# Transformer block: causal attention with layer norms and gated feed-forward network

A Trainium2 kernel in raw Bass, and a series of changes to it. Each change is traced through the code, then its result is given.

The kernel takes 16 quarters of 256 rows through layer norm and Q/K/V, 16 units of four heads through causal attention, and the quarters again through output projection and feed-forward. Body `t` runs unit `t`'s scores, the row maxima of unit `t + 1`, the front work of quarter `t + 6` and the back work of quarter `t - 4`. The sync engine issues every DMA: `store_qk` writes a quarter to `qk_dram`, `stack` loads the next unit into `Qs` and `Ks`, and `maxima_rows` adds its negated maxima. The tensor engine multiplies, scalar evaluates exponentials and high parts, vector handles low parts and reductions, and gpsimd masks diagonal blocks and computes rstd. Counting semaphores order all of it; `exp_done` and `pv_done` start at 2 through vector memsets.

## The inputs

The reference program's inputs, by name, type and shape:

~~~text
L0_attn_x: float32 [4, 1024, 256]
L0_attn_Wq: float32 [256, 256]
L0_attn_Wk: float32 [256, 256]
L0_attn_Wv: float32 [256, 256]
L0_attn_Wo: float32 [256, 256]
L0_attn_bo: float32 [256]
L0_ffn_W1: float32 [1024, 256]
L0_ffn_W2: float32 [256, 1024]
L0_ffn_W3: float32 [1024, 256]
~~~

## The kernel

This version passes the check below.

~~~python
from contextlib import ExitStack
import concourse.bass as bass
from concourse import mybir
F32 = mybir.dt.float32
F32R = mybir.dt.float32r
BF16 = mybir.dt.bfloat16
ALU = mybir.AluOpType
ACT = mybir.ActivationFunctionType
AX = mybir.AxisListType
P = 128
B, S, D, H = 4, 1024, 256, 1024
HEADS, DH = 16, 16
HG = 4
KC = D // P
QT = 256
NQ = B * S // QT
NT = B * HEADS // HG
EPS = 1e-5
SCALE = 0.25
NEG = -1e30
CH = 512
STEPS = [(c, kb) for c in range(S // CH) for kb in range(4 * c + 4)]
PIECES = [(p, i, r) for p in range(2) for i in range(S // P) for r in range(1 if i < 4 else 2)]
NS, NM = len(STEPS), len(PIECES)
M_AT = [0, 3, 3, 3, 3, 3, 3, 2, 2, 2, 0, 0]
M_FROM = [sum(M_AT[:s]) for s in range(NS)]
NF = H // P
X_USE = {
    (1, 1): ("attn", 0), (3, 0): ("lnT", 0), (4, 0): ("ln2T", 0), (4, 1): ("qk", 0), (5, 0): ("ffn", 0),
    (5, 1): ("qk", 1), (6, 0): ("v", 0), (6, 1): ("ffn", 1), (7, 0): ("ffn", 2), (7, 1): ("ffn", 3),
    (8, 0): ("ffn", 4), (8, 1): ("ffn", 5), (9, 0): ("ffn", 6), (9, 1): ("ffn", 7), (10, 0): ("maxT", 0),
    (11, 0): ("down", 0),
}
FRONT_USES = [("lnT", 0), ("qk", 0), ("qk", 1), ("v", 0)]
def uses_of(front, maxima, back):
    kinds = {"lnT": front, "qk": front, "v": front, "maxT": maxima,
             "attn": back, "ln2T": back, "ffn": back, "down": back}
    return [X_USE[k] for k in sorted(X_USE) if kinds[X_USE[k][0]]]
def diagonal(s):
    c, kb = STEPS[s]
    return kb >= 4 * c
def span(s):
    c, kb = STEPS[s]
    q0 = max(CH * c, P * kb)
    return q0, CH * (c + 1) - q0
def piece(k):
    p, i, r = PIECES[k]
    k0 = 512 * r
    w = min(512, P * (i + 1) - k0)
    return p, i, r, k0, w, k0 + w == P * (i + 1)
def block(nc, x, wqT, wkT, wvT, woT, bo, w1T, w3T, w2T, had, ident, upper, out):
    ctx = ExitStack()
    with ctx:
        def sb(name, shape, dt=F32):
            return ctx.enter_context(nc.sbuf_tensor(name, shape, dt))
        def sem(name):
            return ctx.enter_context(nc.semaphore(name))
        qk_dram = nc.dram_tensor("qk_scratch", [B, 2, HEADS, 2, DH, S], F32).ap()
        o_dram = nc.dram_tensor("o_scratch", [NQ, D, QT], F32).ap()
        identF = sb("identF", [P, P])
        hadF = sb("hadF", [P, P])
        upF = sb("upF", [P, P])
        identB = sb("identB", [P, P], BF16)
        maskB = sb("maskB", [P, P], BF16)
        mhalf = sb("mhalf", [P, 2])
        wqk = [sb(f"wqk_{n}", [P, KC, 2 * D], F32R) for n in ("hi", "lo")]
        wv = [sb(f"wv_{n}", [P, KC, D], F32R) for n in ("hi", "lo")]
        wo = sb("wo", [P, KC, D])
        bo_row = sb("bo_row", [1, D])
        bo_r = [sb(f"bo_{n}", [1, D], F32R) for n in ("hi", "lo")]
        ones = sb("ones", [1, P], F32R)
        w13 = [sb(f"w13_{n}", [P, 2, KC, H], F32R) for n in ("hi", "lo")]
        w2 = [sb(f"w2_{n}", [P, NF, D], F32R) for n in ("hi", "lo")]
        spare = sb("spare", [P, 2])
        spare_p = sb("spare_p", [P, NS + 1])
        xa = sb("xa", [P, 2, D])
        xn = sb("xn", [P, 2, D])
        xT = [sb(f"xT_{n}", [P, KC, QT], F32R) for n in ("hi", "lo")]
        qk = [sb(f"qk_{n}", [P, 4, QT], F32R) for n in ("hi", "lo")]
        v_all = sb("v_all", [P, 2 * S // P, D])
        Qs = [sb(f"Qs{i}", [P, 2, S], F32R) for i in range(2)]
        Ks = [sb(f"Ks{i}", [P, 2, S], F32R) for i in range(2)]
        Vg = [sb(f"Vg{i}", [P, S // P, HG, 32]) for i in range(2)]
        Pt = sb("Pt", [P, 2, HG, CH])
        m0 = sb("m0", [P, HG, 8])
        m1 = sb("m1", [P, HG, 4])
        mrow = [sb(f"mrow_{n}", [32, P], F32R) for n in ("hi", "lo")]
        den = sb("den", [P, CH])
        rec = sb("rec", [P, CH])
        On = sb("On", [P, 2, CH])
        work = sb("work", [P, 8, 512])
        xc, oc, an, x1, xn2, yo = (work[:, i, :].rearrange("p (j d) -> p j d", j=2) for i in range(6))
        th = work[:, 6, :].rearrange("p (j d) -> p j d", j=2)
        hf = work[:, 7, :].rearrange("p (j d) -> p j d", j=2)
        hw = sb("hw", [P, QT])
        nT = [sb(f"nT_{n}", [P, KC, QT], F32R) for n in ("hi", "lo")]
        hh = [sb(f"hh_{n}", [P, NF, QT], F32R) for n in ("hi", "lo")]
        st6 = sb("st6", [P, 4, 2, 6])
        mv = sb("mv", [P, 4, 2, 2])
        ve = sb("ve", [P, 4, 2])
        rs = sb("rs", [P, 4, 2])
        nmr = sb("nmr", [P, 4, 2])
        raw = Pt[:].rearrange("p a h q -> p (a h q)")
        flat = work[:].rearrange("p a q -> p (a q)")
        raw_q, raw_k, raw_v = (raw[:, i * 512:(i + 1) * 512].rearrange("p (k n) -> p k n", k=KC) for i in range(3))
        raw_w2 = raw[:, 2048:4096].rearrange("p (c n) -> p c n", c=NF)
        had_a = flat[:, 0:2048].rearrange("p (c n) -> p c n", c=NF)
        had_b = flat[:, 2048:4096].rearrange("p (c n) -> p c n", c=NF)
        raw_w13 = flat.rearrange("p (m k n) -> p m k n", m=2, k=KC)
        Sp = ctx.enter_context(nc.psum_tensor("Sp", [P, 4, 512], F32))
        Mp = ctx.enter_context(nc.psum_tensor("Mp", [P, 2, 512], F32))
        Vp = ctx.enter_context(nc.psum_tensor("Vp", [P, 512], F32))
        Xp = ctx.enter_context(nc.psum_tensor("Xp", [P, 512], F32))
        X2 = Xp[:, :].rearrange("p (j d) -> p j d", j=2)
        consts_in = sem("consts_in")
        proj_in = sem("proj_in")
        w2_in = sem("w2_in")
        w13_in = sem("w13_in")
        small_set = sem("small_set")
        spare_set = sem("spare_set")
        bf_set = sem("bf_set")
        hi_set = sem("hi_set")
        lo_set = sem("lo_set")
        had_done = sem("had_done")
        had_out = sem("had_out")
        fly = sem("fly")
        w2_hi = sem("w2_hi")
        w2_set = sem("w2_set")
        w13_hi = sem("w13_hi")
        w13_set = sem("w13_set")
        xa_in = sem("xa_in")
        a_st, a_mv, a_ve, a_rs, a_xn = (sem(n) for n in ("a_st", "a_mv", "a_ve", "a_rs", "a_xn"))
        a_T, a_hi, a_lo = sem("a_T"), sem("a_hi"), sem("a_lo")
        a_qk, a_qkhi, a_qklo = sem("a_qk"), sem("a_qkhi"), sem("a_qklo")
        qk_out = sem("qk_out")
        a_v, a_vout = sem("a_v"), sem("a_vout")
        stacked = sem("stacked")
        vg_set = sem("vg_set")
        m_full, m_red = sem("m_full"), sem("m_red")
        m_all, m_T, m_hi, m_lo = sem("m_all"), sem("m_T"), sem("m_hi"), sem("m_lo")
        mrow_in = sem("mrow_in")
        s_full, exp_done = sem("s_full"), sem("exp_done")
        p_masked = sem("p_masked")
        pv_done = sem("pv_done")
        n_den, n_rec, n_out = sem("n_den"), sem("n_rec"), sem("n_out")
        o_out = [sem(f"o_out{c}") for c in range(2)]
        xc_in, oc_in = sem("xc_in"), sem("oc_in")
        c_attn, c_down = sem("c_attn"), sem("c_down")
        c_st, c_mv, c_ve, c_rs = (sem(n) for n in ("c_st", "c_mv", "c_ve", "c_rs"))
        c_nmr = sem("c_nmr")
        c_an, c_x1, c_xn2 = sem("c_an"), sem("c_x1"), sem("c_xn2")
        c_T, c_hi, c_lo = sem("c_T"), sem("c_hi"), sem("c_lo")
        f_gu, f_th, f_w, f_h, f_hi, f_lo = (sem(n) for n in ("f_gu", "f_th", "f_w", "f_h", "f_hi", "f_lo"))
        c_yn, c_y, y_out = sem("c_yn"), sem("c_y"), sem("y_out")
        x_rows = x.rearrange("b (q j p) d -> (b q) p j d", j=2, p=P)
        out_rows = out.rearrange("b (q j p) d -> (b q) p j d", j=2, p=P)
        blk = ctx.enter_context(nc.Block())
        @blk.sync
        def _(sp):
            def load_xa(a, first=False):
                if not first:
                    sp.wait_ge(a_xn, a)
                sp.dma_start(xa[:], x_rows[a]).then_inc(xa_in, 16)
            def store_qk(a):
                sp.wait_ge(a_qkhi, 2 * a + 2)
                sp.wait_ge(a_qklo, 2 * a + 2)
                bb, q0 = a // 4, (a % 4) * QT
                for m in range(4):
                    for half in range(2):
                        sp.dma_start(qk_dram[bb, m // 2, 8 * (m % 2):8 * (m % 2) + 8, half, :, bass.ds(q0, QT)],
                                     qk[half][:, m, :].bitcast(F32)).then_inc(qk_out, 16)
            def stack(t, par, quarters, first=False):
                bb, h0 = t // 4, (t % 4) * HG
                if quarters:
                    sp.wait_ge(qk_out, 128 * quarters)
                if first:
                    sp.wait_ge(small_set, 1)
                else:
                    sp.wait_ge(s_full, 2 * NS * (t - 1))
                for h in range(HG):
                    row, p = 64 * (h % 2), h // 2
                    both = lambda n: qk_dram[bb, n, h0 + h].rearrange("a r t -> (a r) t")
                    high = lambda n: qk_dram[bb, n, h0 + h, 0]
                    sp.dma_start(Qs[par][row:row + 32, p, :].bitcast(F32), both(0)).then_inc(stacked, 16)
                    sp.dma_start(Qs[par][row + 32:row + 48, p, :].bitcast(F32), high(0)).then_inc(stacked, 16)
                    sp.dma_start(Ks[par][row:row + 16, p, :].bitcast(F32), high(1)).then_inc(stacked, 16)
                    sp.dma_start(Ks[par][row + 16:row + 48, p, :].bitcast(F32), both(1)).then_inc(stacked, 16)
            def maxima_rows(t, par, front=False):
                sp.wait_ge(m_hi, t + 1)
                sp.wait_ge(m_lo, t + 1)
                for h in range(HG):
                    for half in range(2):
                        row = 64 * (h % 2) + 48 + half
                        if front and h == 3 and half == 1:
                            sp.wait_ge(qk_out, 128 * (t + 6))
                        sp.dma_start(Qs[par][row:row + 1, h // 2, :].bitcast(F32),
                                     mrow[half][8 * h:8 * h + 8, :].bitcast(F32)).then_inc(mrow_in, 16)
            def store_o(t, c):
                sp.wait_ge(n_out, 2 * t + c + 1)
                bb, g = t // 4, t % 4
                for h in range(HG):
                    sp.dma_start(o_dram[bass.ds(4 * bb + 2 * c, 2), bass.ds(64 * g + DH * h, DH), :]
                                 .rearrange("q r t -> r q t"),
                                 On[32 * h:32 * h + DH, c, :].rearrange("p (q t) -> p q t", q=2))\
                      .then_inc(o_out[c], 16)
            def load_back(c, units_stored):
                sp.wait_ge(c_x1, c)
                sp.dma_start(xc, x_rows[c]).then_inc(xc_in, 16)
                for o in o_out:
                    sp.wait_ge(o, 64 * units_stored)
                sp.wait_ge(c_attn, c)
                sp.dma_start(oc, o_dram[c].rearrange("(k p) t -> p k t", p=P)).then_inc(oc_in, 16)
            def store_y(c):
                sp.wait_ge(c_y, c + 1)
                sp.dma_start(out_rows[c], yo).then_inc(y_out, 16)
            def body(t, par, maxima, front, back):
                if maxima:
                    stack(t + 1, (par + 1) % 2, None if front else NQ)
                if front:
                    load_xa(t + 6)
                if back:
                    load_back(t - 4, t)
                store_o(t, 0)
                if front:
                    store_qk(t + 6)
                if maxima:
                    maxima_rows(t + 1, (par + 1) % 2, front)
                store_o(t, 1)
                if back:
                    store_y(t - 4)
            sp.dma_start(xa[:], x_rows[0]).then_inc(xa_in, 16)
            for dst, src in ((raw_q, wqT), (raw_k, wkT), (raw_v, wvT)):
                sp.dma_start(dst, src.rearrange("(k p) n -> p k n", p=P)).then_inc(proj_in, 16)
            for dst, src in ((identF[:], ident), (hadF[:], had), (upF[:], upper),
                             (wo[:], woT.rearrange("(k p) n -> p k n", p=P)), (bo_row[:], bo.rearrange("(o n) -> o n", o=1))):
                sp.dma_start(dst, src).then_inc(consts_in, 16)
            sp.dma_start(raw_w2, w2T.rearrange("(c p) n -> p c n", p=P)).then_inc(w2_in, 16)
            store_qk(0)
            with sp.Fori(1, 6) as a:
                load_xa(a)
                store_qk(a)
            stack(0, 0, 6, first=True)
            maxima_rows(0, 0)
            sp.wait_ge(w2_set, 1)
            for m, src in enumerate((w1T, w3T)):
                sp.dma_start(raw_w13[:, m], src.rearrange("(k p) n -> p k n", p=P)).then_inc(w13_in, 16)
            with sp.Fori(0, 2) as i:
                for par in range(2):
                    body(2 * i + par, par, True, True, False)
            sp.wait_ge(w13_set, 1)
            with sp.Fori(2, 5) as i:
                for par in range(2):
                    body(2 * i + par, par, True, True, True)
            with sp.Fori(5, 7) as i:
                for par in range(2):
                    body(2 * i + par, par, True, False, True)
            body(14, 0, True, False, True)
            body(15, 1, False, False, True)
            with sp.Fori(NQ - 4, NQ) as c:
                load_back(c, NT)
                store_y(c)
            sp.wait_ge(y_out, 16 * NQ)
            sp.wait_ge(qk_out, 16 * 8 * NQ)
            for o in o_out:
                sp.wait_ge(o, 64 * NT)
        @blk.tensor
        def _(pe):
            def split_products(dst, left, right, lcols, rcols, k_chunks):
                n = 0
                for lh, rh in ((0, 0), (0, 1), (1, 0)):
                    for k in range(k_chunks):
                        mm = nc.tensor.matmul(dst, left[lh][:, k, lcols], right[rh][:, k, rcols],
                                              start=(n == 0), stop=(n == 3 * k_chunks - 1))
                        n += 1
                return mm
            def x_read(kind, j, a, t, c):
                done, count = {"lnT": (a_lo, lambda: a + 1), "qk": (a_qklo, lambda: 2 * a + j + 1),
                               "v": (a_vout, lambda: a + 1), "maxT": (m_lo, lambda: t + 1),
                               "attn": (c_an, lambda: c + 1), "ln2T": (c_lo, lambda: c + 1),
                               "ffn": (f_h, lambda: 8 * c + j + 1), "down": (c_yn, lambda: c + 1)}[kind]
                pe.wait_ge(done, count())
            def x_use(kind, j, a, t, c):
                if kind == "lnT":
                    pe.wait_ge(a_xn, a + 1)
                    for k in range(KC):
                        for i in range(2):
                            mm = nc.tensor.transpose(Xp[:, k * QT + i * P:k * QT + (i + 1) * P],
                                                     xn[:, i, k * P:(k + 1) * P], identF[:])
                    mm.then_inc(a_T, 1)
                elif kind == "qk":
                    pe.wait_ge(a_hi, a + 1)
                    pe.wait_ge(a_lo, a + 1)
                    for i in range(2):
                        m = 2 * j + i
                        mm = split_products(Xp[:, i * QT:(i + 1) * QT], wqk, xT, slice(m * P, (m + 1) * P),
                                            slice(0, QT), KC)
                    mm.then_inc(a_qk, 1)
                elif kind == "v":
                    for i in range(2):
                        mm = split_products(Xp[:, i * D:(i + 1) * D], xT, wv, slice(i * P, (i + 1) * P),
                                            slice(0, D), KC)
                    mm.then_inc(a_v, 1)
                elif kind == "maxT":
                    pe.wait_ge(m_all, t + 1)
                    nc.tensor.transpose(Xp[0:32, 0:P], m0[:].rearrange("p h i -> p (h i)"), identF[:])\
                      .then_inc(m_T, 1)
                elif kind == "attn":
                    pe.wait_ge(oc_in, 16 * (c + 1))
                    for i in range(2):
                        dst = Xp[:, i * D:(i + 1) * D]
                        for k in range(KC):
                            nc.tensor.matmul(dst, oc[:, k, i * P:(i + 1) * P], wo[:, k, :], start=(k == 0), stop=False)
                        for half in range(2):
                            mm = nc.tensor.matmul(dst, ones[0:1, :], bo_r[half][0:1, :], start=False, stop=(half == 1))
                    mm.then_inc(c_attn, 1)
                elif kind == "ln2T":
                    pe.wait_ge(c_xn2, c + 1)
                    for k in range(KC):
                        for i in range(2):
                            mm = nc.tensor.transpose(Xp[:, k * QT + i * P:k * QT + (i + 1) * P],
                                                     xn2[:, i, k * P:(k + 1) * P], identF[:])
                    mm.then_inc(c_T, 1)
                elif kind == "ffn":
                    if j == 0:
                        pe.wait_ge(c_hi, c + 1)
                        pe.wait_ge(c_lo, c + 1)
                    for m in range(2):
                        w = [w13[h][:, m] for h in range(2)]
                        mm = split_products(Xp[:, m * QT:(m + 1) * QT], w, nT, slice(j * P, (j + 1) * P),
                                            slice(0, QT), KC)
                    mm.then_inc(f_gu, 1)
                elif kind == "down":
                    pe.wait_ge(f_hi, 8 * c + 8)
                    pe.wait_ge(f_lo, 8 * c + 8)
                    for i in range(2):
                        mm = split_products(Xp[:, i * D:(i + 1) * D], hh, w2, slice(i * P, (i + 1) * P),
                                            slice(0, D), NF)
                    mm.then_inc(c_down, 1)
            def max_piece(t, par, k):
                p, i, r, k0, w, diag = piece(k)
                if k == 0:
                    pe.wait_ge(stacked, 256 * (t + 1))
                pe.wait_ge(m_red, NM * t + k)
                for half in range(2):
                    lo = 64 * half
                    mm = nc.tensor.matmul(Mp[:, half, 0:w], Qs[par][lo:lo + 48, p, i * P:(i + 1) * P],
                                          Ks[par][lo:lo + 48, p, k0:k0 + w], start=True, stop=not diag)
                if diag:
                    for half in range(2):
                        mm = nc.tensor.matmul(Mp[:, half, w - P:w], identB[:], maskB[:], start=False, stop=True)
                mm.then_inc(m_full, 1)
            def scores(t, par, s, p):
                c, kb = STEPS[s]
                q0, n = span(s)
                if s == 0 and p == 0:
                    pe.wait_ge(mrow_in, 128 * (t + 1))
                pe.wait_ge(exp_done, 2 * NS * t + 2 * s + p + 1)
                for half in range(2):
                    lo = 64 * half
                    mm = nc.tensor.matmul(Sp[:, 2 * p + half, 0:n], Ks[par][lo:lo + 50, p, kb * P:(kb + 1) * P],
                                          Qs[par][lo:lo + 50, p, q0:q0 + n], start=True, stop=True)
                mm.then_inc(s_full, 1)
            def pv(t, par, s):
                c, kb = STEPS[s]
                q0, n = span(s)
                if s == 0:
                    pe.wait_ge(vg_set, t + 1)
                if kb == 0:
                    pe.wait_ge(n_out, 2 * t + c)
                if diagonal(s):
                    pe.wait_ge(p_masked, 8 * t + 4 * c + kb - 4 * c + 1)
                else:
                    pe.wait_ge(exp_done, 2 * NS * t + 2 * s + 4)
                for h in range(HG):
                    mm = nc.tensor.matmul(Vp[32 * h:32 * h + 32, CH - n:CH], Vg[par][:, kb, h, :],
                                          Pt[:, s % 2, h, 0:n], start=(kb == 0), stop=(kb == 4 * c + 3))
                mm.then_inc(pv_done, 1)
            def body(t, par, second, maxima, front, back):
                used = uses_of(front, maxima, back)
                before = None
                for s in range(NS):
                    m = list(range(M_FROM[s], M_FROM[s] + M_AT[s])) if maxima else []
                    for place in range(2):
                        if len(m) > place:
                            max_piece(t + 1, (par + 1) % 2, m[place])
                        if second:
                            scores(t, par, s, place)
                        u = X_USE.get((s, place))
                        if u in used:
                            if before:
                                x_read(*before, t + 6, t + 1, t - 4)
                            else:
                                if second:
                                    pe.wait_ge(m_lo, t + 1)
                                if back:
                                    pe.wait_ge(c_yn, t - 4)
                            x_use(*u, t + 6, t + 1, t - 4)
                            before = u
                    if len(m) > 2:
                        max_piece(t + 1, (par + 1) % 2, m[2])
                    if second and s:
                        pv(t, par, s - 1)
                if second:
                    pv(t, par, NS - 1)
            pe.wait_ge(consts_in, 16 * 5)
            pe.wait_ge(hi_set, 4)
            pe.wait_ge(lo_set, 4)
            pe.wait_ge(small_set, 1)
            with pe.Fori(0, 6) as a:
                pe.wait_ge(a_vout, a)
                for n, u in enumerate(FRONT_USES):
                    if n:
                        x_read(*FRONT_USES[n - 1], a, None, None)
                    x_use(*u, a, None, None)
            pe.wait_ge(bf_set, 2)
            for k in range(NM):
                max_piece(0, 0, k)
            pe.wait_ge(a_vout, 6)
            x_use("maxT", 0, None, 0, None)
            pe.wait_ge(w2_in, 16)
            for c in range(NF):
                mm = nc.tensor.matmul(Sp[:, c // 2, (c % 2) * D:(c % 2 + 1) * D], hadF[:], raw_w2[:, c, :],
                                      start=True, stop=True)
            mm.then_inc(had_done, 1)
            pe.wait_ge(had_out, 1)
            with pe.Fori(0, 2) as i:
                for par in range(2):
                    body(2 * i + par, par, True, True, True, False)
            pe.wait_ge(w13_set, 1)
            with pe.Fori(2, 5) as i:
                for par in range(2):
                    body(2 * i + par, par, True, True, True, True)
            with pe.Fori(5, 7) as i:
                for par in range(2):
                    body(2 * i + par, par, True, True, False, True)
            body(14, 0, True, True, False, True)
            body(15, 1, True, False, False, True)
            with pe.Fori(16, 20) as t:
                body(t, 0, False, False, False, True)
        @blk.scalar
        def _(act):
            def copy(dst, src, **kw):
                return nc.scalar.activation(dst, src, ACT.Copy, **kw)
            def x_reader(kind, j, a, t, c, reused=True):
                if kind == "lnT":
                    act.wait_ge(a_T, a + 1)
                    act.wait_ge(a_v, a)
                    copy(xT[0][:].rearrange("p k t -> p (k t)"), Xp[:, :]).then_inc(a_hi, 1)
                elif kind == "qk":
                    act.wait_ge(a_qk, 2 * a + j + 1)
                    act.wait_ge(qk_out, 128 * a)
                    copy(qk[0][:, 2 * j:2 * j + 2, :], X2).then_inc(a_qkhi, 1)
                elif kind == "v":
                    act.wait_ge(a_v, a + 1)
                    if reused:
                        act.wait_ge(vg_set, a - 4)
                    copy(v_all[:, bass.ds(2 * (a % 8), 2), :], X2).then_inc(a_vout, 1)
                elif kind == "maxT":
                    act.wait_ge(m_T, t + 1)
                    act.wait_ge(mrow_in, 128 * t)
                    copy(mrow[0][:], Xp[0:32, 0:P]).then_inc(m_hi, 1)
                elif kind == "ln2T":
                    act.wait_ge(c_T, c + 1)
                    act.wait_ge(f_gu, 8 * c)
                    copy(nT[0][:].rearrange("p k t -> p (k t)"), Xp[:, :]).then_inc(c_hi, 1)
                elif kind == "ffn":
                    act.wait_ge(f_gu, 8 * c + j + 1)
                    nc.scalar.activation(th[:, j % 2, :], Xp[:, 0:QT], ACT.Tanh, scale=0.5).then_inc(f_th, 1)
                    if j:
                        hidden_hi(c, j - 1)
            def hidden_hi(c, j):
                act.wait_ge(f_h, 8 * c + j + 1)
                act.wait_ge(c_down, c)
                copy(hh[0][:, j, :], hf[:, j % 2, :]).then_inc(f_hi, 1)
            def normalise(c, which):
                act.wait_ge(c_nmr, 2 * c + which + 1)
                if which == 0:
                    act.wait_ge(c_x1, c)
                else:
                    act.wait_ge(c_y, c)
                n = 1 + 2 * which
                dst = an if which == 0 else yn
                for i in range(2):
                    last = nc.scalar.activation(dst[:, i, :], X2[:, i, :], ACT.Identity, bias=nmr[:, n, i:i + 1],
                                                scale=rs[:, n, i:i + 1])
                last.then_inc(c_an if which == 0 else c_yn, 1)
            def exps(t, s, p):
                _, n = span(s)
                act.wait_ge(s_full, 2 * NS * t + 2 * s + p + 1)
                act.wait_ge(pv_done, NS * t + s + 1)
                nc.scalar.activation(Pt[:, s % 2, 2 * p:2 * p + 2, 0:n], Sp[:, 2 * p:2 * p + 2, 0:n], ACT.Exp,
                                     scale=SCALE).then_inc(exp_done, 1)
            yn = an
            def body(t, second, maxima, front, back):
                used = uses_of(front, maxima, back)
                for s in range(NS):
                    if back and s == 10:
                        hidden_hi(t - 4, 7)
                    for place in range(2):
                        if second:
                            exps(t, s, place)
                        u = X_USE.get((s, place))
                        if u in used:
                            x_reader(*u, t + 6, t + 1, t - 4)
                    if back and s == 2:
                        normalise(t - 4, 0)
                    if back and s == 11:
                        normalise(t - 4, 1)
            act.wait_ge(proj_in, 48)
            copy(wqk[0][:, :, 0:D], raw_q).then_inc(hi_set, 1)
            copy(wqk[0][:, :, D:2 * D], raw_k).then_inc(hi_set, 1)
            copy(wv[0][:], raw_v).then_inc(hi_set, 1)
            act.wait_ge(consts_in, 16 * 5)
            copy(bo_r[0][:], bo_row[:]).then_inc(hi_set, 1)
            with act.Fori(0, 6) as a:
                for u in FRONT_USES:
                    x_reader(*u, a, None, None, reused=False)
            x_reader("maxT", 0, None, 0, None)
            act.wait_ge(had_done, 1)
            copy(flat[:, 0:2048], Sp[:].rearrange("p b n -> p (b n)"), scale=1.0 / 64).then_inc(had_out, 1)
            act.wait_ge(fly, 12)
            copy(w2[0][:], had_b).then_inc(w2_hi, 1)
            with act.Fori(0, 2) as i:
                for par in range(2):
                    body(2 * i + par, True, True, True, False)
            act.wait_ge(w13_in, 32)
            copy(w13[0][:], raw_w13).then_inc(w13_hi, 1)
            with act.Fori(2, 5) as i:
                for par in range(2):
                    body(2 * i + par, True, True, True, True)
            with act.Fori(5, 7) as i:
                for par in range(2):
                    body(2 * i + par, True, True, False, True)
            body(14, True, True, False, True)
            body(15, True, False, False, True)
            with act.Fori(16, 20) as t:
                body(t, False, False, False, True)
        @blk.vector
        def _(dve):
            def minus_hi(dst, src, hi):
                return nc.vector.tensor_tensor(dst, src, hi.bitcast(F32), ALU.subtract)
            def stats(n, src, k, s_st, s_mv, s_ve):
                for i in range(2):
                    last = nc.vector.bn_stats(st6[:, n, i, :], src[:, i, :])
                last.then_inc(s_st, 1)
                dve.wait_ge(s_st, k + 1)
                nc.vector.memset(spare[0:1, 0:1], 0.0)
                for i in range(2):
                    last = nc.vector.bn_aggr(mv[:, n, i, :], st6[:, n, i, :])
                last.then_inc(s_mv, 1)
                dve.wait_ge(s_mv, k + 1)
                nc.vector.tensor_scalar(ve[:, n, :], mv[:, n, :, 1], EPS, None, ALU.add).then_inc(s_ve, 1)
            def apply_ln(n, dst, src, done):
                for i in range(2):
                    last = nc.vector.tensor_scalar(dst[:, i, :], src[:, i, :], mv[:, n, i, 0:1], rs[:, n, i:i + 1],
                                                   ALU.subtract, ALU.mult)
                last.then_inc(done, 1)
            def front_stats(a):
                dve.wait_ge(xa_in, 16 * (a + 1))
                stats(0, xa, a, a_st, a_mv, a_ve)
            def front_ln(a):
                dve.wait_ge(a_rs, a + 1)
                dve.wait_ge(a_T, a)
                apply_ln(0, xn, xa, a_xn)
            def shift(n, c, which):
                dve.wait_ge(c_rs, 3 * c + n)
                nc.vector.scalar_tensor_tensor(nmr[:, n, :], mv[:, n, :, 0], -1.0, rs[:, n, :], ALU.mult, ALU.mult)\
                  .then_inc(c_nmr, 1)
            def back_ln2(c):
                dve.wait_ge(c_rs, 3 * c + 2)
                dve.wait_ge(c_T, c)
                apply_ln(2, xn2, x1, c_xn2)
            def x_reader(kind, j, a, t, c):
                if kind == "lnT":
                    dve.wait_ge(a_hi, a + 1)
                    minus_hi(xT[1][:].rearrange("p k t -> p (k t)"), Xp[:, :], xT[0][:].rearrange("p k t -> p (k t)"))\
                        .then_inc(a_lo, 1)
                elif kind == "qk":
                    dve.wait_ge(a_qkhi, 2 * a + j + 1)
                    minus_hi(qk[1][:, 2 * j:2 * j + 2, :], X2, qk[0][:, 2 * j:2 * j + 2, :])\
                        .then_inc(a_qklo, 1)
                elif kind == "maxT":
                    dve.wait_ge(m_hi, t + 1)
                    minus_hi(mrow[1][:], Xp[0:32, 0:P], mrow[0][:]).then_inc(m_lo, 1)
                elif kind == "ln2T":
                    dve.wait_ge(c_hi, c + 1)
                    minus_hi(nT[1][:].rearrange("p k t -> p (k t)"), Xp[:, :], nT[0][:].rearrange("p k t -> p (k t)"))\
                        .then_inc(c_lo, 1)
                elif kind == "ffn":
                    dve.wait_ge(f_th, 8 * c + j + 1)
                    nc.vector.scalar_tensor_tensor(hw[:], th[:, j % 2, :], 1.0, Xp[:, 0:QT], ALU.add, ALU.mult)\
                      .then_inc(f_w, 1)
                    dve.wait_ge(f_w, 8 * c + j + 1)
                    if j >= 2:
                        dve.wait_ge(f_lo, 8 * c + j - 1)
                    else:
                        dve.wait_ge(f_lo, 8 * c)
                    nc.vector.tensor_tensor(hf[:, j % 2, :], hw[:], Xp[:, QT:2 * QT], ALU.mult)\
                      .then_inc(f_h, 1)
            def reduce_piece(t, k):
                p, i, r, k0, w, diag = piece(k)
                if k == 0:
                    dve.wait_ge(m_T, t)
                dve.wait_ge(m_full, NM * t + k + 1)
                dst = m0[:, 2 * p:2 * p + 2, i] if r == 0 else m1[:, 2 * p:2 * p + 2, i - 4]
                nc.vector.tensor_reduce(dst, Mp[:, :, 0:w], AX.X, ALU.max, negate=True).then_inc(m_red, 1)
            def join_maxima(t):
                dve.wait_ge(m_red, NM * (t + 1))
                nc.vector.tensor_tensor(m0[:, :, 4:8], m0[:, :, 4:8], m1[:], ALU.min).then_inc(m_all, 1)
            def normalise_o(t, c):
                dve.wait_ge(pv_done, NS * t + 4 + 8 * c + 2)
                nc.vector.memset(spare[0:1, 0:1], 0.0)
                nc.vector.stream_shuffle(den[:], Vp[:, :], [16] * 32).then_inc(n_den, 1)
                dve.wait_ge(n_den, 2 * t + c + 1)
                nc.vector.reciprocal(rec[:], den[:]).then_inc(n_rec, 1)
                dve.wait_ge(n_rec, 2 * t + c + 1)
                dve.wait_ge(o_out[c], 64 * t)
                nc.vector.tensor_tensor(On[:, c, :], Vp[:, :], rec[:], ALU.mult).then_inc(n_out, 1)
            def body(t, second, maxima, front, back):
                used = uses_of(front, maxima, back)
                for s in range(NS):
                    m = list(range(M_FROM[s], M_FROM[s] + M_AT[s])) if maxima else []
                    if back and s == 2:
                        dve.wait_ge(c_attn, t - 4 + 1)
                        stats(1, X2, 3 * (t - 4), c_st, c_mv, c_ve)
                    if back and s == 3:
                        dve.wait_ge(c_x1, t - 4 + 1)
                        stats(2, x1, 3 * (t - 4) + 1, c_st, c_mv, c_ve)
                    if front and s == 1:
                        front_stats(t + 6)
                    for place in range(2):
                        if len(m) > place:
                            reduce_piece(t + 1, m[place])
                        if place == 0 and back and s == 2:
                            shift(1, t - 4, 0)
                        u = X_USE.get((s, place))
                        if u in used:
                            x_reader(*u, t + 6, t + 1, t - 4)
                    if len(m) > 2:
                        reduce_piece(t + 1, m[2])
                    if front and s == 2:
                        front_ln(t + 6)
                    if back and s == 3:
                        back_ln2(t - 4)
                    if maxima and s == 9:
                        join_maxima(t + 1)
                    if second and s == 4:
                        normalise_o(t, 0)
                    if back and s == 11:
                        dve.wait_ge(c_down, t - 4 + 1)
                        stats(3, X2, 3 * (t - 4) + 2, c_st, c_mv, c_ve)
                        shift(3, t - 4, 1)
                if second:
                    normalise_o(t, 1)
            nc.vector.memset(mhalf[:], -0.5)
            nc.vector.memset(ones[:].bitcast(F32), 1.0)
            for i in range(2):
                nc.vector.memset(Ks[i][32:64, :, :].bitcast(F32), 1.0)
                nc.vector.memset(Ks[i][96:128, :, :].bitcast(F32), 1.0)
                nc.vector.memset(Vg[i][:, :, :, DH:32], 1.0)
            nc.vector.memset(spare[:, 0:1], 0.0).then_inc(exp_done, 2)
            nc.vector.memset(spare[:, 1:2], 0.0).then_inc(pv_done, 2)
            nc.vector.memset(den[:, 0:2], 0.0).then_inc(small_set, 1)
            dve.wait_ge(proj_in, 48)
            for n, (dst, src, hi) in enumerate(((wqk[1][:, :, 0:D], raw_q, wqk[0][:, :, 0:D]),
                                                (wqk[1][:, :, D:2 * D], raw_k, wqk[0][:, :, D:2 * D]),
                                                (wv[1][:], raw_v, wv[0][:]),
                                                (bo_r[1][:], bo_row[:], bo_r[0][:]))):
                dve.wait_ge(hi_set, n + 1)
                minus_hi(dst, src, hi).then_inc(lo_set, 1)
            nc.vector.tensor_copy(identB[:], identF[:]).then_inc(bf_set, 1)
            nc.vector.tensor_scalar(maskB[:], upF[:], NEG, None, ALU.mult).then_inc(bf_set, 1)
            with dve.Fori(0, 6) as a:
                front_stats(a)
                front_ln(a)
                for u in FRONT_USES:
                    x_reader(*u, a, None, None)
            for k in range(NM):
                reduce_piece(0, k)
            join_maxima(0)
            x_reader("maxT", 0, None, 0, None)
            with dve.Fori(0, 2) as i:
                for par in range(2):
                    body(2 * i + par, True, True, True, False)
            with dve.Fori(2, 5) as i:
                for par in range(2):
                    body(2 * i + par, True, True, True, True)
            with dve.Fori(5, 7) as i:
                for par in range(2):
                    body(2 * i + par, True, True, False, True)
            body(14, True, True, False, True)
            body(15, True, False, False, True)
            with dve.Fori(16, 20) as t:
                body(t, False, False, False, True)
        @blk.gpsimd
        def _(pool):
            def rstd(n, s_ve, s_rs, k):
                pool.wait_ge(s_ve, k + 1)
                nc.gpsimd.tensor_tensor(rs[:, n, :], ve[:, n, :], mhalf[:], ALU.pow).then_inc(s_rs, 1)
            def place_v(t, par, quarters):
                pool.wait_ge(a_vout, quarters)
                if not isinstance(t, int):
                    pool.wait_ge(pv_done, NS * (t - 1) + 2)
                src = v_all[:, bass.ds(8 * ((t // 4) % 2), 8), bass.ds(64 * (t % 4), 64)]\
                    .rearrange("p k (h d) -> p k h d", h=HG)
                nc.gpsimd.tensor_copy(Vg[par][:, :, :, 0:DH], src).then_inc(vg_set, 1)
            def mask(t, s):
                pool.wait_ge(exp_done, 2 * NS * t + 2 * s + 4)
                nc.gpsimd.tensor_tensor(spare_p[0:1, s + 1:s + 2], spare_p[0:1, 0:1], spare_p[0:1, 0:1], ALU.add)
                v = Pt[:, s % 2, :, 0:P]
                nc.gpsimd.affine_select(out=v, in_=v, compare_op=ALU.is_ge, fill=0.0, base=0,
                                        pattern=[[0, HG], [1, P]], channel_multiplier=-1).then_inc(p_masked, 1)
            def hidden_lo(c, j):
                pool.wait_ge(f_hi, 8 * c + j + 1)
                pool.wait_ge(c_down, c)
                nc.gpsimd.tensor_tensor(hh[1][:, j, :], hf[:, j % 2, :], hh[0][:, j, :].bitcast(F32), ALU.subtract)\
                  .then_inc(f_lo, 1)
            def body(t, par, second, maxima, front, back):
                c = t - 4
                for s in range(NS):
                    if second and diagonal(s):
                        mask(t, s)
                    if front and s == 1:
                        rstd(0, a_ve, a_rs, t + 6)
                    if back and s == 2:
                        rstd(1, c_ve, c_rs, 3 * c)
                        pool.wait_ge(c_an, c + 1)
                        pool.wait_ge(xc_in, 16 * (c + 1))
                        nc.gpsimd.tensor_tensor(x1, an, xc, ALU.add).then_inc(c_x1, 1)
                    if back and s == 3:
                        rstd(2, c_ve, c_rs, 3 * c + 1)
                    if maxima and s == 4:
                        place_v(t + 1, (par + 1) % 2, t + 5 if front else NQ)
                    if back:
                        for j in {6: (0,), 7: (1,), 8: (2, 3), 9: (4, 5), 10: (6, 7)}.get(s, ()):
                            hidden_lo(c, j)
                    if back and s == 11:
                        rstd(3, c_ve, c_rs, 3 * c + 2)
                        pool.wait_ge(c_yn, c + 1)
                        pool.wait_ge(y_out, 16 * c)
                        nc.gpsimd.tensor_tensor(yo, an, x1, ALU.add).then_inc(c_y, 1)
            nc.gpsimd.memset(spare_p[:], 0.0).then_inc(spare_set, 1)
            pool.wait_ge(spare_set, 1)
            pool.wait_ge(small_set, 1)
            with pool.Fori(0, 6) as a:
                rstd(0, a_ve, a_rs, a)
            place_v(0, 0, 4)
            pool.wait_ge(had_out, 1)
            for n, (src, dst) in enumerate(((had_a, had_b), (had_b, had_a), (had_a, had_b))):
                if n:
                    pool.wait_ge(fly, 4 * n)
                for q in range(4):
                    c = (q >> n << (n + 1)) + q % 2 ** n
                    o = c + 2 ** n
                    nc.gpsimd.tensor_tensor(dst[:, c, :], src[:, c, :], src[:, o, :], ALU.add)
                    nc.gpsimd.tensor_tensor(dst[:, o, :], src[:, c, :], src[:, o, :], ALU.subtract).then_inc(fly, 1)
            pool.wait_ge(w2_hi, 1)
            nc.gpsimd.tensor_tensor(w2[1][:], had_b, w2[0][:].bitcast(F32), ALU.subtract).then_inc(w2_set, 1)
            with pool.Fori(0, 2) as i:
                for par in range(2):
                    body(2 * i + par, par, True, True, True, False)
            pool.wait_ge(w13_hi, 1)
            nc.gpsimd.tensor_tensor(w13[1][:].rearrange("p m k n -> p (m k n)"), flat,
                                    w13[0][:].rearrange("p m k n -> p (m k n)").bitcast(F32), ALU.subtract)\
              .then_inc(w13_set, 1)
            with pool.Fori(2, 5) as i:
                for par in range(2):
                    body(2 * i + par, par, True, True, True, True)
            with pool.Fori(5, 7) as i:
                for par in range(2):
                    body(2 * i + par, par, True, True, False, True)
            body(14, 0, True, True, False, True)
            body(15, 1, True, False, False, True)
            with pool.Fori(16, 20) as t:
                body(t, 0, False, False, False, True)
def kernel(**inputs):
    import numpy as np
    import concourse.bacc as bacc
    from concourse.bass_utils import run_bass_kernel_spmd
    n = np.arange(P)
    had = np.ones((1, 1), np.float32)
    while had.shape[0] < P:
        had = np.block([[had, had], [had, -had]])
    arrays = {
        "x": inputs["L0_attn_x"],
        "wqT": inputs["L0_attn_Wq"].T, "wkT": inputs["L0_attn_Wk"].T, "wvT": inputs["L0_attn_Wv"].T,
        "woT": inputs["L0_attn_Wo"].T, "bo": inputs["L0_attn_bo"],
        "w1T": inputs["L0_ffn_W1"].T, "w3T": inputs["L0_ffn_W3"].T, "w2T": inputs["L0_ffn_W2"].T,
        "had": had.astype(np.float32), "ident": np.eye(P, dtype=np.float32),
        "upper": (n[None, :] > n[:, None]).astype(np.float32),
    }
    nc = bacc.Bacc("TRN2", target_bir_lowering=False, num_devices=1)
    feeds, args = {}, []
    for name, a in arrays.items():
        a = np.ascontiguousarray(a)
        feeds[f"in_{name}"] = a
        args.append(nc.dram_tensor(f"in_{name}", a.shape, mybir.dt.from_np(a.dtype), kind="ExternalInput").ap())
    out = nc.dram_tensor("out_0", (B, S, D), F32, kind="ExternalOutput").ap()
    block(nc, *args, out)
    r = run_bass_kernel_spmd(nc, [feeds], core_ids=[0])
    return r.results[0]["out_0"]
~~~

## The check

Each version is built for the chip and then run in the instruction-level simulator with its race detector on. The run must end, and the outputs must be finite and agree with the reference within bounds. A version can fail by a data race (a PSUM bank conflict among them), a semaphore race, a deadlock, NaN or inf, wrong values, a read of memory that it has not written, or a refusal by the build. The simulator fills memory that was never written with NaN and refuses most reads of bytes that still belong to an earlier tile.

## Change 1, to the kernel above

~~~diff
--- before.py
+++ after.py
@@ -191,8 +191,6 @@
                 for h in range(HG):
                     for half in range(2):
                         row = 64 * (h % 2) + 48 + half
-                        if front and h == 3 and half == 1:
-                            sp.wait_ge(qk_out, 128 * (t + 6))
                         sp.dma_start(Qs[par][row:row + 1, h // 2, :].bitcast(F32),
                                      mrow[half][8 * h:8 * h + 8, :].bitcast(F32)).then_inc(mrow_in, 16)
             def store_o(t, c):
~~~

The change removes the qk_out wait that maxima_rows performed before its last mrow copy in the front bodies. Two things are to be checked: whether every qk_dram quarter that stack reads with quarters set to None has landed through some remaining chain of waits, and whether the stores of one quarter finish reading qk before the scalar and vector engines overwrite it.

In front body t, `stack(t + 1, ...)` reads quarters up to 4 * ((t + 1) // 4) + 3, which never exceeds t + 4. One body earlier the sync engine passed `store_qk(t + 5)`, which waits for `a_qkhi` at 2 * (t + 5) + 2. Scalar raises that count behind `act.wait_ge(qk_out, 128 * a)` with a = t + 5. At 128 per quarter this is quarters 0 to t + 4 in full, since quarter t + 5 is stored only afterwards. At t = 3 quarters 4 to 7 are read and 0 to 7 have landed; at t = 7 it is 8 to 11 and 0 to 11. At t = 0, `stack(0, 0, 6, first=True)` has already covered six quarters. The first place holds.

Scalar writes `qk[0]` for quarter a behind `qk_out` 128 * a, the full count of all earlier stores; the Trainium skill's page "DMA: Bandwidth & Descriptors" says only the full count means the data landed. Vector writes `qk[1]` behind `a_qkhi` 2 * a + j + 1, so behind scalar's passed wait. Both halves are free when they are overwritten.

Verdict: it passes the check.

Result: the version passed the check.

## Change 2, to the kernel above

~~~diff
--- before.py
+++ after.py
@@ -72,7 +72,7 @@
         w13 = [sb(f"w13_{n}", [P, 2, KC, H], F32R) for n in ("hi", "lo")]
         w2 = [sb(f"w2_{n}", [P, NF, D], F32R) for n in ("hi", "lo")]
         spare = sb("spare", [P, 2])
-        spare_p = sb("spare_p", [P, NS + 1])
+        spare_p = sb("spare_p", [P, 2])
         xa = sb("xa", [P, 2, D])
         xn = sb("xn", [P, 2, D])
         xT = [sb(f"xT_{n}", [P, KC, QT], F32R) for n in ("hi", "lo")]
@@ -706,7 +706,7 @@
                 nc.gpsimd.tensor_copy(Vg[par][:, :, :, 0:DH], src).then_inc(vg_set, 1)
             def mask(t, s):
                 pool.wait_ge(exp_done, 2 * NS * t + 2 * s + 4)
-                nc.gpsimd.tensor_tensor(spare_p[0:1, s + 1:s + 2], spare_p[0:1, 0:1], spare_p[0:1, 0:1], ALU.add)
+                nc.gpsimd.tensor_tensor(spare_p[0:1, 1:2], spare_p[0:1, 0:1], spare_p[0:1, 0:1], ALU.add)
                 v = Pt[:, s % 2, :, 0:P]
                 nc.gpsimd.affine_select(out=v, in_=v, compare_op=ALU.is_ge, fill=0.0, base=0,
                                         pattern=[[0, HG], [1, P]], channel_multiplier=-1).then_inc(p_masked, 1)
~~~

The change shrinks spare_p to two columns and makes every mask call write its column 1 instead of a column per step. Two things are to be checked: whether the writes of spare_p[0:1, 1:2] by successive mask calls are ordered against each other, and whether every access to spare_p stays inside two columns and reads only what the memset behind spare_set has written.

`mask(0, 0)` writes `spare_p[0:1, 1:2]`, and only the `affine_select` after it raises a semaphore, `p_masked`. `mask(0, 1)` writes the same column behind `exp_done` 6: the starting 2, two exps of step 0 and two of step 1. `exps(0, 1, p)` waits for `s_full` and for `pv_done` 2, which the vector memset supplies. The tensor engine issues step 1's scores ahead of `pv(0, 0, 0)`, the first instruction to await `p_masked`. So nothing behind `exp_done` 6 passes through the first mask, and the two writes of column 1 are unordered.

`spare_p` is now `[P, 2]`. `memset(spare_p[:], 0.0)` fills both columns, `pool.wait_ge(spare_set, 1)` follows it, both inputs are column 0 and the output is column 1. Bounds and initialisation hold.

A chip would not be harmed: both writes store 0.0 + 0.0 at partition 0, and the Trainium skill's page "TensorE: Matmul & The Clock Gate" calls GPSIMD strict FIFO per Q7 core. The race detector still asks for a semaphore between them, and it meets this pair at the second mask of unit 0.

Verdict: it fails with a data race.

Result: the version failed with a data race.

~~~text
RaceCondition: Single-core race (core 0)
WRITE(spare_p) without proper synchronization with prior op WRITE(spare_p) which is Pool instruction #44, but this WRITE is only synchronized with Pool instructions through #43.
Prior Instruction I-9489 :  PL TensorTensor wait:S[exp_done]>=R[Pool_tmp_9486] out=[dt.float32@spare_p_set+1:[[2, 1], [1, 1]]] in=[dt.float32@spare_p_set:[[2, 1], [1, 1]], dt.float32@spare_p_set:[[2, 1], [1, 1]]] op=AluOpType.add 
Current Instruction I-9494 :  PL TensorTensor wait:S[exp_done]>=R[Pool_tmp_9491] out=[dt.float32@spare_p_set+1:[[2, 1], [1, 1]]] in=[dt.float32@spare_p_set:[[2, 1], [1, 1]], dt.float32@spare_p_set:[[2, 1], [1, 1]]] op=AluOpType.add 
~~~

## Change 3, to the kernel above

~~~diff
--- before.py
+++ after.py
@@ -192,7 +192,7 @@
                     for half in range(2):
                         row = 64 * (h % 2) + 48 + half
                         if front and h == 3 and half == 1:
-                            sp.wait_ge(qk_out, 128 * (t + 6))
+                            sp.wait_ge(qk_out, 128 * (t + 5))
                         sp.dma_start(Qs[par][row:row + 1, h // 2, :].bitcast(F32),
                                      mrow[half][8 * h:8 * h + 8, :].bitcast(F32)).then_inc(mrow_in, 16)
             def store_o(t, c):
~~~

The change lowers the qk_out threshold in maxima_rows from 128 * (t + 6) to 128 * (t + 5). Two things are to be checked: whether every qk_dram quarter that a later stack reads with quarters set to None is known to have landed, and whether the stores of the newest quarter finish reading qk before the scalar and vector engines write it again.

`maxima_rows` is called from body b with `t + 1`, so its threshold is now 128 * (b + 6), the count of quarters 0 to b + 5. The next body's `stack` loads unit b + 2 and reads up to quarter 4 * ((b + 2) // 4) + 3, at most b + 5. At b = 6 that is quarters 8 to 11 against 1536 = 12 * 128. Stores of quarter b + 6 are already in flight, yet they cannot stand in for missing counts: `store_qk(b + 6)` waited for `a_qkhi` 2 * (b + 6) + 2, which scalar raises behind `qk_out` 128 * (b + 6). Every quarter read has landed. `stack(1, ...)` in body 0 is covered by the opening wait for six quarters.

The newest quarter, b + 6, lies outside the threshold. Its buffers are next written for a = b + 7, where scalar's copy into `qk[0]` stands behind `act.wait_ge(qk_out, 128 * a)`, all eight stores of quarter b + 6 included. Vector's `minus_hi` into `qk[1]` waits for `a_qkhi` 2 * a + j + 1, which that copy raises. The stores finish reading before either half changes.

Verdict: it passes the check.

Result: the version passed the check.
